# Cross-attention with normalised queries and keys, then a ternary-weight feed-forward block

A Trainium2 kernel in raw Bass, and a series of changes to it. Each change is traced through the code, then its result is given.

`attention_block` walks the batch in `PAIRS` of two members, and each pair in `UNITS` steps of `G` = 4 heads for one member. The PE multiplies bf16 high and low halves through `product`. ScalarE, VectorE and GpSimd split operands, normalise and form the softmax, and the sync queue loads, transposes and stores. The two banks of `shared_ps` rotate over a numbered list of uses, ordered by `shared_done` and `shared_free`. For the query norm, ScalarE and GpSimd place squares in `qsq_split`, `query_squares` sums them with `ones`, and `query_scale` raises `qvar` to the power -0.5; the same bytes later hold `yT`. `ffn_block` then runs on the stored rows, and explicit semaphores order every engine.

## The inputs

The reference program's inputs, by name, type and shape:

~~~text
x: float32 [32, 100, 512]
ctx_1024: float32 [32, 361, 256]
g_xattn: float32 [1]
g_ffn: float32 [1]
L0_xattn_Wq: float32 [512, 2048]
L0_xattn_Wk: float32 [256, 2048]
L0_xattn_Wv: float32 [256, 2048]
L0_xattn_Wo: float32 [2048, 512]
L0_xattn_gq: float32 [128]
L0_xattn_gk: float32 [128]
L0_ffn_w_gate: float32 [2048, 512]
L0_ffn_w_up: float32 [2048, 512]
L0_ffn_w_down: float32 [512, 2048]
~~~

## The kernel

This version passes the check below. Parts that the changes do not touch are left out, as marked.

~~~python
import concourse.bass as bass
from concourse import mybir
from contextlib import ExitStack
F32 = mybir.dt.float32
BF16 = mybir.dt.bfloat16
ALU = mybir.AluOpType
ACT = mybir.ActivationFunctionType
AX_X = mybir.AxisListType.X
EPS = 1e-5
ROUND = 1.5 * 2.0 ** 23
QMAX = 127.0
def started(value):
    return not isinstance(value, int) or value > 0
def product(pe, out, w_hi, w_lo, m_hi, m_lo, first, last):
    pe.matmul(out, w_hi, m_hi, start=first, stop=False)
    pe.matmul(out, w_hi, m_lo, start=False, stop=False)
    return pe.matmul(out, w_lo, m_hi, start=False, stop=last)
def attention_block(nc, x, ctx, g_xattn, wq, wk, wv, wo, gq, gk, x1, wk_split, wq_split, w_scale, w_ffn, w_tern):
    B, SQ, DM = x.shape
    _, SK, DC = ctx.shape
    D = gq.shape[0]
    INNER = wq.shape[1]
    H = INNER // D
    P = 128
    PAIRS = B // 2
    QT = 2 * SQ
    G = 4
    NG = H // G
    UNITS = 2 * NG
    CM = DM // P
    CC = DC // P
    KVT = -(-SK // P)
    KV = [min(P, SK - t * P) for t in range(KVT)]
    SKP = SK + SK % 2
    SKF = KVT * P
    SQR = -(-SQ // 16) * 16
    PAD = -(-(P - SQ) // 16) * 16
    NT = DM // P
    TWO = 2
    QD = G // TWO
    YB = NT // TWO
    PIECE = INNER // 2
    MATRICES, W_COLS = w_ffn.shape[0] // P, w_ffn.shape[1]
    CHUNKS = 16
    CHUNK = W_COLS // CHUNKS
    SUM_PAIR, TERN_PAIR = 1, 8
    assert (TERN_PAIR - SUM_PAIR - 1) * UNITS >= MATRICES * CHUNKS <= (PAIRS - 1 - TERN_PAIR) * UNITS
    ctx_rows = ctx.rearrange("b s d -> (b s) d")
    x_rows = x.rearrange("b s d -> (b s) d")
    def shared_uses(first, last):
        order = []
        if first:
            order += [("x", 0), ("x", 1)]
            for u in (UNITS - 3, UNITS - 1):
                order += [("q", u, k) for k in range(QD)] + [("qss", u)]
            order += [("m", UNITS, 0), ("m", UNITS, 1)]
        for u in [] if first else range(1, UNITS, 2):
            v = u + 1
# ... lines 59 to 73 left out
    def has_keys(u, last):
        return u + 2 < UNITS or not last
    def has_scores(u, last):
        return u + 1 < UNITS or not last
    def has_mixed(u, last):
        return u < UNITS or not last
    def more_queries(u, last):
        return u % 2 == 1 and ((u + 3) // 2 < NG or not last)
    AT_FIRST = {k: n for n, k in enumerate(shared_uses(True, False))}
    AT_LOOP = {k: n for n, k in enumerate(shared_uses(False, False))}
    AT_LAST = {k: n for n, k in enumerate(shared_uses(False, True))}
    USES = len(AT_LOOP)
    assert USES % 2 == 0
    def use(i, key):
        if isinstance(i, int) and i < 0:
            return AT_FIRST[key], AT_FIRST[key] % 2
        last = isinstance(i, int) and i == PAIRS - 1
        k = (AT_LAST if last else AT_LOOP)[key] + len(AT_FIRST)
        return i * USES + k, k % 2
    def unit(i, u):
        return i * UNITS + u
    def sum_chunk_of(i, u):
        n = (i - SUM_PAIR) * UNITS + u - 1
        return n if 0 <= n < MATRICES * CHUNKS else None
    def tern_chunk_of(i, u):
        n = (i - TERN_PAIR) * UNITS + u - 1
        return n if 0 <= n < MATRICES * CHUNKS else None
    def head(i, u, h):
        return i * (UNITS * G) + (u * G + h)
    def tile(i, u, t):
        return i * (UNITS * KVT) + (u * KVT + t)
    def keys_turned(i, u):
        return i * (UNITS // 2 * KVT * 16) + (u // 2 + 1) * (KVT * 16)
    def probs_turned(i, u):
        return i * (UNITS // 2 * 32) + (u // 2 + 1) * 32
    with ExitStack() as stack:
        def sb(name, shape, dt):
            return stack.enter_context(nc.sbuf_tensor(name, shape, dt))
        def sem(name):
            return stack.enter_context(nc.semaphore(name))
# ... lines 114 to 116 left out
        wo_hi, wo_lo = sb("wo_hi", [P, H, DM], BF16), sb("wo_lo", [P, H, DM], BF16)
        early = sb("early", [P, 3 * PIECE], F32)
        prob = early[0:SQ, 0:2 * G * SK].rearrange("p (b h s) -> p b h s", b=2, h=G)
        pT = sb("pT", [P, 2, QD, 2, TWO, KVT, SQR], BF16)
        uT = sb("uT", [P, 2, CC, G, QT], BF16)
        uT_hi, uT_lo = uT[:, 0, :, :, :], uT[:, 1, :, :, :]
        lent_p = pT[:, :, :, :, :, :, :].rearrange("p b k a h t q -> p (b k a h t q)").bitcast(F32)
        lent_u = uT[:, :, :, :, :].rearrange("p a c h q -> p (a c h q)").bitcast(F32)
        slots = [early[:, k * PIECE:(k + 1) * PIECE] for k in range(3)]
        slots += [lent_p[:, k * PIECE:(k + 1) * PIECE] for k in range(2)] + [lent_u[:, 0:PIECE]]
        STAGES = len(slots)
        khat, ksq = sb("khat", [P, 2, G * D], F32), sb("ksq", [P, 2, G * D], F32)
        ctx_early = khat[:, :, :].rearrange("p a n -> p (a n)")[:, 0:KVT * DC].rearrange("p (t d) -> p t d", t=KVT)
        ksplit = sb("ksplit", [P, KVT, 2, G * D], BF16)
        kT = sb("kT", [P, 2, 2, G, SKF], BF16)
        ctx_raw = sb("ctx_raw", [P, KVT, DC], F32)
        nat = sb("nat", [P, 2, 2, KVT, 2, DC], BF16)
        ctxT = sb("ctxT", [P, 2, 2, CC, SKF], BF16)
        xin = sb("xin", [SQ, 2, DM], F32)
        xT_hi, xT_lo = sb("xT_hi", [P, CM, QT], BF16), sb("xT_lo", [P, CM, QT], BF16)
        qT_hi, qT_lo = sb("qT_hi", [P, 2, G, QT], BF16), sb("qT_lo", [P, 2, G, QT], BF16)
        qsq, qsq_split = sb("qsq", [P, TWO, QT], F32), sb("qsq_split", [P, 2 * G * QT + PAD], BF16)
        qsq_hi, qsq_lo = (qsq_split[:, a * G * QT:(a + 1) * G * QT].rearrange("p (h q) -> p h q", h=G)
                          for a in range(2))
        psplit = sb("psplit", [SQR, QD, 2, TWO, SKF], BF16)
        oT_hi, oT_lo = sb("oT_hi", [P, G, QT], BF16), sb("oT_lo", [P, G, QT], BF16)
        assert NT == G
        yT = qsq_split[:, 0:2 * G * QT].bitcast(F32).rearrange("p (m q) -> p m q", m=NT)
        xres = sb("xres", [SQ, 2, DM], F32)
        w_raw, w_out = sb("w_raw", [P, CHUNK], F32), sb("w_out", [P, CHUNK], BF16)
        w_abs, w_part = sb("w_abs", [P, MATRICES, CHUNKS], F32), sb("w_part", [P, MATRICES], F32)
        w_ones, w_inv = early[:, 2 * G * SK:2 * G * SK + P], sb("w_inv", [P, MATRICES], F32)
        ident, ones = sb("ident", [P, P], F32), sb("ones", [P, 2], BF16)
        minus_half, zeros = sb("minus_half", [P, 2 * G], F32), sb("zeros", [P, P], BF16)
        g_row = sb("g_row", [P, 3], F32)
        gqk, gate = sb("gqk", [P, 1], F32), sb("gate", [P, 1], F32)
        ln_st, ln_mv = sb("ln_st", [SQ, 2, 6], F32), sb("ln_mv", [SQ, 2, 2], F32)
        ln_var, ln_rstd = sb("ln_var", [SQ, 2], F32), sb("ln_rstd", [SQ, 2], F32)
        kss, kvar, krs = (sb(n, [P, 2, G], F32) for n in ("kss", "kvar", "krs"))
        qvar, qrs = sb("qvar", [SQ, 2 * G], F32), sb("qrs", [SQ, 2, 2 * G], F32)
        nmax, nbias = sb("nmax", [SQ, 2, G], F32), sb("nbias", [SQ, 2, G], F32)
        den, rden = sb("den", [SQ, 2, G], F32), sb("rden", [SQ, 2, G], F32)
        def bank(name):
            return stack.enter_context(nc.psum_tensor(name, [P, 512], F32))
        keys_ps = [bank(f"keys_ps{n}") for n in range(2)]
        score_ps = [bank(f"score_ps{n}") for n in range(2)]
        shared_ps = [bank(f"shared_ps{n}") for n in range(2)]
        y_ps = [bank(f"y_ps{n}") for n in range(YB)]
        w_in = [sem(f"w_in{n}") for n in range(STAGES)]
        w_hi_done, w_lo_done = sem("w_hi_done"), sem("w_lo_done")
        consts_ready, ident_zero, small_in = sem("consts_ready"), sem("ident_zero"), sem("small_in")
        gqk_ready, gate_ready = sem("gqk_ready"), sem("gate_ready")
        ctx_in = [sem(f"ctx_in{b}") for b in range(2)]
        x_in = [sem(f"x_in{b}") for b in range(2)]
        xres_in = [sem(f"xres_in{b}") for b in range(2)]
        x1_out = [sem(f"x1_out{b}") for b in range(2)]
        nat_hi_done, nat_ready, nat_zero = sem("nat_hi_done"), sem("nat_ready"), sem("nat_zero")
        ctxT_in = [sem(f"ctxT_in{b}") for b in range(2)]
        ln_st_done, ln_mv_done = sem("ln_st_done"), sem("ln_mv_done")
        ln_var_done, ln_rstd_done, xhat_ready = sem("ln_var_done"), sem("ln_rstd_done"), sem("xhat_ready")
        keys_done, ksq_done, kss_done = sem("keys_done"), sem("ksq_done"), sem("kss_done")
        kvar_done, krs_done, khat_done = sem("kvar_done"), sem("krs_done"), sem("khat_done")
        k_hi_done, k_lo_done = sem("k_hi_done"), sem("k_lo_done")
        kT_in = [sem(f"kT_in{b}") for b in range(2)]
        scored, nmax_done, nbias_done = sem("scored"), sem("nmax_done"), sem("nbias_done")
        exp_done, rden_done = sem("exp_done"), sem("rden_done")
        p_hi_done, p_lo_done = sem("p_hi_done"), sem("p_lo_done")
        pT_in = [sem(f"pT_in{b}") for b in range(2)]
        shared_done, shared_free = sem("shared_done"), sem("shared_free")
        xT_hi_done, u_hi_done = sem("xT_hi_done"), sem("u_hi_done")
        q_hi_done, q_sq_done, o_hi_done = sem("q_hi_done"), sem("q_sq_done"), sem("o_hi_done")
        q_sqhi_done, q_sqlo_done, sq_zero = sem("q_sqhi_done"), sem("q_sqlo_done"), sem("sq_zero")
        qrs_done, y_done, y_free, p_zero = sem("qrs_done"), sem("y_done"), sem("y_free"), sem("p_zero")
        y_turned, y_added = sem("y_turned"), sem("y_added")
        w_raw_in, w_summed, w_ones_ready, w_part_done, w_total_done = (
            sem(n) for n in ("w_raw_in", "w_summed", "w_ones_ready", "w_part_done", "w_total_done"))
        w_scale_done, w_inv_done, w_scaled, w_clipped, w_rounded, w_tern_out, w_tern_in = (
            sem(n) for n in ("w_scale_done", "w_inv_done", "w_scaled", "w_clipped", "w_rounded", "w_tern_out", "w_tern_in"))
        pieces = []
        for w, hi, lo, n in ((wk, wk_hi, wk_lo, CC), (wq, wq_hi, wq_lo, CM), (wv, wv_hi, wv_lo, CC)):
            for c in range(n):
                for cols in (slice(a, a + PIECE) for a in range(0, INNER, PIECE)):
                    pieces.append((w[c * P:(c + 1) * P, cols], hi[:, c, cols], lo[:, c, cols]))
            if hi is wk_hi:
                WK_PIECES = len(pieces)
            if hi is wq_hi:
                WQ_PIECES = len(pieces)
        wo_heads = wo.rearrange("(h p) n -> p h n", p=P)
        PER = PIECE // DM
        for h in range(0, H, PER):
            pieces.append((wo_heads[:, h:h + PER, :], wo_hi[:, h:h + PER, :], wo_lo[:, h:h + PER, :]))
        def staged(n, like):
            s = slots[n % STAGES]
            return s if len(like.shape) == 2 else s.rearrange("p (h n) -> p h n", h=PER)
        block = stack.enter_context(nc.Block())
        @block.sync
        def _(sp):
# ... lines 214 to 231 left out
            def load_x(j, b, dst, s):
                sp.dma_start(dst[:, b, :], x_rows[bass.ds((j * 2 + b) * SQ, SQ), :]).then_inc(s[b], 16)
            def store(i, b):
                sp.wait_ge(y_added, i * 2 + (b + 2))
                sp.dma_start(x1[bass.ds((i * 2 + b) * SQ, SQ), :], xres[:, b, :]).then_inc(x1_out[b], 16)
# ... lines 237 to 243 left out
            def turn_probs(i, u, k):
                b = u % 2
                sp.wait_ge(p_lo_done, head(i, u, (k + 1) * TWO))
                sp.dma_start_transpose(pT[:, b, k, :, :, :, :].rearrange("p a h t q -> p (a h t) q"),
                                       psplit[:, k, :, :, :].rearrange("q a h s -> q (a h s)")
                                       ).then_inc(pT_in[b], 16)
            load_ctx(0, 0, ctx_raw), load_ctx(0, 1, ctx_early)
            for b in range(2):
                load_x(0, b, xin, x_in)
            for n, (src, hi, lo) in enumerate(pieces):
                if n == STAGES:
                    sp.wait_ge(nat_zero, 1)
                    turn_ctx(0, 0, 0), turn_ctx(0, 1, 0)
                if n >= STAGES:
                    sp.wait_ge(w_lo_done, n - STAGES + 1)
                sp.dma_start(staged(n, hi), src).then_inc(w_in[n % STAGES], 16)
                if n == WQ_PIECES + STAGES - 1:
                    for u in (UNITS, UNITS + 1):
# ... lines 262 to 268 left out
            def chunk_at(n):
                return slice(n // CHUNKS * P, (n // CHUNKS + 1) * P), slice(n % CHUNKS * CHUNK, (n % CHUNKS + 1) * CHUNK)
            def load_chunk(i, u):
                n, m = sum_chunk_of(i, u), tern_chunk_of(i, u)
# ... lines 273 to 281 left out
            def store_chunk(i, u):
                m = tern_chunk_of(i, u)
                if m is not None:
                    rows, cols = chunk_at(m)
                    sp.wait_ge(w_rounded, m + 1)
                    sp.dma_start(w_tern[rows, cols], w_out[:, :]).then_inc(w_tern_out, 16)
            def load_ternary(u):
# ... lines 289 to 293 left out
                for m, part, parts in {4: ((0, 0, 4),), 5: ((0, 1, 4),), 6: ((0, 2, 4), (0, 3, 4), (1, 0, 4)),
                                       7: ((1, 1, 4), (1, 2, 4), (1, 3, 4)), 8: ((2, 0, 2), (2, 1, 2))}.get(u, ()):
                    if m == 2 and part == 0:
                        sp.wait_ge(keys_done, tile(PAIRS - 1, UNITS - 1, KVT - 1) + 1)
                    cols = slice(part * (W_COLS // parts), (part + 1) * (W_COLS // parts))
                    dst = gate_up[:, m, cols] if m < 2 else down[:, cols]
                    sp.dma_start(dst, w_tern[m * P:(m + 1) * P, cols]).then_inc(w_tern_in, 16)
# ... lines 301 to 336 left out
        def _(eng):
            pe = nc.tensor
            def shared_bank(i, key):
                n, k = use(i, key)
                if started(n - 1):
                    eng.wait_ge(shared_free, n - 1)
                return shared_ps[k]
            def keys(i, u, t):
# ... lines 345 to 348 left out
                if started(n - 1):
                    eng.wait_ge(khat_done, n - 1)
                cols = slice(t * P, t * P + KV[t])
                for c in range(CC):
                    last = product(pe, keys_ps[(u + t) % 2][0:KV[t], :], ctxT[:, b, 0, c, cols], ctxT[:, b, 1, c, cols],
                                   wk_hi[:, c, hg * G * D:(hg + 1) * G * D], wk_lo[:, c, hg * G * D:(hg + 1) * G * D],
                                   c == 0, c == CC - 1)
                last.then_inc(keys_done, 1)
            def scores(i, u, h):
# ... lines 358 to 361 left out
                if started(n - 1):
                    eng.wait_ge(exp_done, n - 1)
                qs = slice(b * SQ, (b + 1) * SQ)
                product(pe, score_ps[h % 2][0:SQ, 0:SK], qT_hi[:, g, h, qs], qT_lo[:, g, h, qs],
                        kT[:, b, 0, h, 0:SK], kT[:, b, 1, h, 0:SK], True, True).then_inc(scored, 1)
            def mixed(i, u, c, par):
                v = u % UNITS
                b, r = v % 2, par if u < UNITS else 1 - par
                ps = shared_bank(i, ("m", u, c))
                if c == 0:
                    eng.wait_ge(nat_ready, ((i + u // UNITS) * 2 + b + 1) * KVT)
                    eng.wait_ge(pT_in[b], probs_turned(i, u))
                for t in range(KVT):
                    cols, rows = slice(c * P, (c + 1) * P), slice(0, KV[t])
                    last = product(pe, ps[:, 0:G * SQ], nat[rows, r, b, t, 0, cols], nat[rows, r, b, t, 1, cols],
                                   pT[rows, b, :, 0, :, t, 0:SQ], pT[rows, b, :, 1, :, t, 0:SQ], t == 0, t == KVT - 1)
                last.then_inc(shared_done, 1)
            def turn_x(i, b):
                ps = shared_bank(i, ("x", b))
                eng.wait_ge(xhat_ready, (i + 1) * 2 + b + 1)
                for c in range(CM):
                    last = pe.transpose(ps[:, c * SQ:(c + 1) * SQ], xin[:, b, c * P:(c + 1) * P], ident[0:SQ, 0:SQ])
                last.then_inc(shared_done, 1)
            def queries(i, u, k):
                hg = (u + 3) // 2
                ps = shared_bank(i, ("q", u, k))
                if hg == NG and k == 0:
                    eng.wait_ge(shared_free, use(i, ("x", 1))[0] + 1)
                for j in range(TWO):
                    h = hg % NG * G + k * TWO + j
                    for c in range(CM):
                        last = product(pe, ps[:, j * QT:(j + 1) * QT], wq_hi[:, c, h * D:(h + 1) * D],
                                       wq_lo[:, c, h * D:(h + 1) * D], xT_hi[:, c, :], xT_lo[:, c, :],
                                       c == 0, c == CM - 1)
                last.then_inc(shared_done, 1)
            def query_squares(i, u):
                ps = shared_bank(i, ("qss", u))
                eng.wait_ge(q_sqlo_done, i * (NG * QD) + ((u + 3) // 2 + 1) * QD)
                for b in range(2):
                    for h in range(G):
                        out, hi, lo = ps[:, b * G + h:b * G + h + 1], h * QT + b * SQ, (G + h) * QT + b * SQ
                        pe.matmul(out, qsq_split[:, hi:hi + P], ones[:, 0:1], start=True, stop=False)
                        last = pe.matmul(out, qsq_split[:, lo:lo + P], ones[:, 0:1], start=False, stop=True)
                last.then_inc(shared_done, 1)
            def heads_out(i, u, k):
                hg = (u - 2) // 2
                ps = shared_bank(i, ("o", u, k))
                if k == 0:
                    eng.wait_ge(shared_free, use(i, ("m", u - 1, CC - 1))[0] + 1)
                for j in range(TWO):
                    h = k * TWO + j
                    cols = slice((hg * G + h) * D, (hg * G + h + 1) * D)
                    for c in range(CC):
                        last = product(pe, ps[:, j * QT:(j + 1) * QT], wv_hi[:, c, cols], wv_lo[:, c, cols],
                                       uT_hi[:, c, h, :], uT_lo[:, c, h, :], c == 0, c == CC - 1)
                last.then_inc(shared_done, 1)
            def project(i, u, m):
                hg = (u - 2) // 2
                out = y_ps[m // TWO][:, m % TWO * QT:(m % TWO + 1) * QT]
                if hg == 0 and m % TWO == 0:
                    eng.wait_ge(y_added, i * 2 + 1)
                    if i == TERN_PAIR - 1:
                        eng.wait_ge(w_scale_done, 1)
                    pe.matmul(y_ps[m // TWO][:, 0:TWO * QT], zeros[:, :], wk_hi[:, 0, 0:TWO * QT],
                              start=True, stop=False)
                for h in range(G):
                    if m == 0 and h % TWO == 0:
                        eng.wait_ge(shared_free, use(i, ("o", u, h // TWO))[0] + 1)
                    last = product(pe, out, wo_hi[:, hg * G + h, m * P:(m + 1) * P],
                                   wo_lo[:, hg * G + h, m * P:(m + 1) * P], oT_hi[:, h, :], oT_lo[:, h, :],
                                   False, hg == NG - 1 and h == G - 1 and m % TWO == TWO - 1)
                if hg == NG - 1 and m % TWO == TWO - 1:
                    last.then_inc(y_done, 1)
            def turn_y(i, b):
                eng.wait_ge(y_free, (i + 1) * YB)
                for m in range(NT):
                    last = pe.transpose(y_ps[b][0:SQ, m * P:(m + 1) * P], yT[:, m, b * SQ:(b + 1) * SQ], ident[:, :])
                last.then_inc(y_turned, 1)
            def weight_totals(i):
                eng.wait_ge(w_ones_ready, 1)
                eng.wait_ge(w_part_done, 1)
                eng.wait_ge(y_added, i * 2 + 1)
                pe.matmul(y_ps[0][:, 0:MATRICES], w_ones[:, :], w_part[:, :], start=True,
                          stop=True).then_inc(w_total_done, 1)
            def first_turn(i, u):
                keys(i, u + 2, 0), keys(i, u + 2, 1)
                scores(i, u + 1, 0), scores(i, u + 1, 1)
                keys(i, u + 2, 2)
                scores(i, u + 1, 2), scores(i, u + 1, 3)
                mixed(i, u, 0, 1), mixed(i, u, 1, 1)
# ... lines 452 to 517 left out
        def _(eng):
            act = nc.scalar
            def copy(out, in_):
                return act.activation(out, in_, ACT.Copy)
            def keys_square(i, u, t):
                eng.wait_ge(keys_done, tile(i, u, t) + 1)
                act.activation(ksq[0:KV[t], (u + t) % 2, :], keys_ps[(u + t) % 2][0:KV[t], :],
                               ACT.Square).then_inc(ksq_done, 1)
            def keys_hi(i, u, t):
                eng.wait_ge(khat_done, tile(i, u, t) + 1)
                if t == 0 and started(unit(i, u)):
                    eng.wait_ge(kT_in[1 - u % 2], keys_turned(i, u - 1))
                copy(ksplit[0:KV[t], t, 0, :], khat[0:KV[t], (u + t) % 2, :]).then_inc(k_hi_done, 1)
            def softmax_exp(i, u, h):
                v = u % UNITS
                b, r = v % 2, v % 2 * G + h
                eng.wait_ge(nbias_done, head(i, u, h) + 1)
                act.activation(prob[:, b, h, :], score_ps[h % 2][0:SQ, 0:SK], ACT.Exp, bias=nbias[:, b, h:h + 1],
                               scale=qrs[:, v // 2 % 2, r:r + 1], accum_out=den[:, b, h:h + 1]).then_inc(exp_done, 1)
# ... lines 537 to 543 left out
            def mixed_hi(i, u, c):
                n, k = use(i, ("m", u, c))
                eng.wait_ge(shared_done, n + 1)
                copy(uT_hi[:, c, :, (u % 2) * SQ:(u % 2 + 1) * SQ],
                     shared_ps[k][:, 0:G * SQ].rearrange("p (h q) -> p h q", h=G)).then_inc(u_hi_done, 1)
            def turn_x_hi(i, b):
                n, k = use(i, ("x", b))
                eng.wait_ge(shared_done, n + 1)
                copy(xT_hi[:, :, b * SQ:(b + 1) * SQ],
                     shared_ps[k][:, 0:CM * SQ].rearrange("p (c q) -> p c q", c=CM)).then_inc(xT_hi_done, 1)
            def queries_square(i, u, k):
# ... lines 555 to 557 left out
                if started(i * (NG * QD) + (u + 3) // 2 * QD + k):
                    eng.wait_ge(q_sqlo_done, i * (NG * QD) + (u + 3) // 2 * QD + k)
                act.activation(qsq[:, :, :], ps, ACT.Square).then_inc(q_sq_done, 1)
                act.activation(qsq_hi[:, heads, :], ps, ACT.Square).then_inc(q_sqhi_done, 1)
            def queries_hi(i, u, k):
                n, p = use(i, ("q", u, k))
                g, heads = (u + 3) // 2 % 2, slice(k * TWO, (k + 1) * TWO)
                eng.wait_ge(shared_done, n + 1)
                ps = shared_ps[p][:, 0:TWO * QT].rearrange("p (h q) -> p h q", h=TWO)
                act.activation(qT_hi[:, g, heads, :], ps, ACT.Copy, scale=gqk[:, 0:1]).then_inc(q_hi_done, 1)
            def heads_out_hi(i, u, k):
                n, p = use(i, ("o", u, k))
                eng.wait_ge(shared_done, n + 1)
                copy(oT_hi[:, k * TWO:(k + 1) * TWO, :],
                     shared_ps[p][:, 0:TWO * QT].rearrange("p (h q) -> p h q", h=TWO)).then_inc(o_hi_done, 1)
            def weight_chunk(i, u):
                n, m = sum_chunk_of(i, u), tern_chunk_of(i, u)
# ... lines 575 to 663 left out
            def weights_hi(first, end):
                for n in range(first, end):
                    src, hi, lo = pieces[n]
                    eng.wait_ge(w_in[n % STAGES], 16 * (n // STAGES + 1))
                    copy(hi, staged(n, hi)).then_inc(w_hi_done, 1)
            weights_hi(0, WK_PIECES)
            eng.wait_ge(gqk_ready, 1)
# ... lines 671 to 688 left out
        def _(eng):
            dve = nc.vector
            def low(out, in_, hi):
                return dve.tensor_tensor(out, in_, hi, ALU.subtract)
            def sum_keys(i, u, t):
                k = (u + t) % 2
                eng.wait_ge(ksq_done, tile(i, u, t) + 1)
                dve.tensor_reduce(kss[0:KV[t], k, :], ksq[0:KV[t], k, :].rearrange("p (h d) -> p h d", h=G),
                                  AX_X, ALU.add).then_inc(kss_done, 1)
# ... lines 698 to 706 left out
            def row_max(i, u, h):
                b = u % 2
                eng.wait_ge(scored, head(i, u, h) + 1)
                dve.tensor_reduce(nmax[:, b, h:h + 1], score_ps[h % 2][0:SQ, 0:SK], AX_X, ALU.max,
                                  negate=True).then_inc(nmax_done, 1)
            def row_bias(i, u, h):
                v = u % UNITS
# ... lines 714 to 719 left out
            def row_sum(i, u, h):
                b = u % 2
                eng.wait_ge(exp_done, head(i, u, h) + 1)
                dve.reciprocal(rden[:, b, h:h + 1], den[:, b, h:h + 1]).then_inc(rden_done, 1)
            def probs_lo(i, u, h):
                b = u % 2
                eng.wait_ge(p_hi_done, head(i, u, h) + 1)
                dve.scalar_tensor_tensor(out=psplit[0:SQ, h // TWO, 1, h % TWO, 0:SK], in0=prob[:, b, h, :],
                                         scalar=rden[:, b, h:h + 1], in1=psplit[0:SQ, h // TWO, 0, h % TWO, 0:SK],
                                         op0=ALU.mult, op1=ALU.subtract).then_inc(p_lo_done, 1)
            def mixed_lo(i, u, c):
                n, k = use(i, ("m", u, c))
                eng.wait_ge(u_hi_done, i * (UNITS * CC) + (u * CC + c + 1))
                cols = slice((u % 2) * SQ, (u % 2 + 1) * SQ)
                low(uT_lo[:, c, :, cols], shared_ps[k][:, 0:G * SQ].rearrange("p (h q) -> p h q", h=G),
                    uT_hi[:, c, :, cols]).then_inc(shared_free, 1)
# ... lines 736 to 741 left out
            def x_stats(i, b):
                eng.wait_ge(x_in[b], (i + 2) * 16)
                dve.bn_stats(ln_st[:, b, :], xin[:, b, :]).then_inc(ln_st_done, 1)
                eng.wait_ge(ln_st_done, (i + 1) * 2 + b + 1)
                dve.bn_aggr(ln_mv[:, b, :], ln_st[:, b, :]).then_inc(ln_mv_done, 1)
            def layernorm(i, b):
                eng.wait_ge(ln_rstd_done, (i + 1) * 2 + b + 1)
                dve.tensor_scalar(xin[:, b, :], xin[:, b, :], ln_mv[:, b, 0:1], ln_rstd[:, b:b + 1],
                                  ALU.subtract, ALU.mult).then_inc(xhat_ready, 1)
# ... lines 751 to 771 left out
            def project_out(i, k):
                eng.wait_ge(y_done, i * YB + k + 1)
                dve.tensor_copy(yT[:, k * TWO:(k + 1) * TWO, :],
                                y_ps[k][:, 0:TWO * QT].rearrange("p (h q) -> p h q", h=TWO)).then_inc(y_free, 1)
            def residual(i, b):
                eng.wait_ge(y_turned, i * 2 + (b + 1))
# ... lines 778 to 781 left out
            def weight_sums():
                eng.wait_ge(w_summed, MATRICES * CHUNKS)
                dve.tensor_reduce(w_part[:, :], w_abs[:, :, :], AX_X, ALU.add).then_inc(w_part_done, 1)
# ... lines 785 to 888 left out
            def weights_lo(first, end):
                for n in range(first, end):
                    src, hi, lo = pieces[n]
                    eng.wait_ge(w_hi_done, n + 1)
                    low(lo, staged(n, hi), hi).then_inc(w_lo_done, 1)
            weights_lo(0, WK_PIECES)
            eng.wait_ge(nat_ready, 2 * KVT)
# ... lines 896 to 917 left out
        def _(eng):
            pool = nc.gpsimd
            def key_scale(i, u, t):
                k, n = (u + t) % 2, tile(i, u, t)
                eng.wait_ge(kss_done, n + 1)
                pool.tensor_scalar(kvar[0:KV[t], k, :], kss[0:KV[t], k, :], 1.0 / D, EPS,
                                   ALU.mult, ALU.add).then_inc(kvar_done, 1)
                eng.wait_ge(kvar_done, n + 1)
                pool.tensor_tensor(krs[0:KV[t], k, :], kvar[0:KV[t], k, :], minus_half[0:KV[t], 0:G],
                                   ALU.pow).then_inc(krs_done, 1)
            def keys_lo(i, u, t):
                eng.wait_ge(k_hi_done, tile(i, u, t) + 1)
                pool.tensor_tensor(ksplit[0:KV[t], t, 1, :], khat[0:KV[t], (u + t) % 2, :], ksplit[0:KV[t], t, 0, :],
                                   ALU.subtract).then_inc(k_lo_done, 1)
            def query_squares_lo(i, u, k):
                heads = slice(k * TWO, (k + 1) * TWO)
                n = i * (NG * QD) + ((u + 3) // 2 * QD + k + 1)
                eng.wait_ge(q_sq_done, n)
                eng.wait_ge(q_sqhi_done, n)
                pool.tensor_tensor(qsq_lo[:, heads, :], qsq[:, :, :], qsq_hi[:, heads, :],
                                   ALU.subtract).then_inc(q_sqlo_done, 1)
            def query_scale(i, u):
                n, k = use(i, ("qss", u))
                eng.wait_ge(shared_free, n + 1)
                pool.tensor_tensor(qrs[:, (u + 3) // 2 % 2, :], qvar[:, :], minus_half[0:SQ, 0:2 * G],
                                   ALU.pow).then_inc(qrs_done, 1)
            def deviation(i, b):
                n = (i + 1) * 2 + b + 1
                eng.wait_ge(ln_mv_done, n)
                pool.tensor_scalar(ln_var[:, b:b + 1], ln_mv[:, b, 1:2], EPS, None,
                                   ALU.add).then_inc(ln_var_done, 1)
                eng.wait_ge(ln_var_done, n)
                pool.tensor_tensor(ln_rstd[:, b:b + 1], ln_var[:, b:b + 1], minus_half[0:SQ, 0:1],
                                   ALU.pow).then_inc(ln_rstd_done, 1)
            def split_ctx(j, b, t, par, raw):
                n = (j * 2 + b) * KVT + t
                if t == 0:
                    eng.wait_ge(ctx_in[b], (j + 1) * 32)
                    if not (isinstance(j, int) and j == 0):
                        eng.wait_ge(shared_done, use(j - 1, ("m", 1, CC - 1))[0] + 1)
                pool.tensor_copy(nat[0:KV[t], par, b, t, 0, :], raw[0:KV[t], t, :]).then_inc(nat_hi_done, 1)
                eng.wait_ge(nat_hi_done, n + 1)
                pool.tensor_tensor(nat[0:KV[t], par, b, t, 1, :], raw[0:KV[t], t, :], nat[0:KV[t], par, b, t, 0, :],
                                   ALU.subtract).then_inc(nat_ready, 1)
            def round_chunk(i, u):
                m = tern_chunk_of(i, u)
                if (i, u) == (SUM_PAIR, 1):
                    eng.wait_ge(w_lo_done, len(pieces))
                    pool.memset(w_ones[:, :], 1.0).then_inc(w_ones_ready, 1)
                if m is not None:
                    eng.wait_ge(w_scaled, m + 1)
                    pool.tensor_scalar(w_raw[:, :], w_raw[:, :], ROUND + 1.0, ROUND - 1.0,
                                       ALU.min, ALU.max).then_inc(w_clipped, 1)
                    if m > 0:
                        eng.wait_ge(w_tern_out, m * 16)
                    eng.wait_ge(w_clipped, m + 1)
                    pool.tensor_scalar(w_out[:, :], w_raw[:, :], -ROUND, 1.0, ALU.add, ALU.mult).then_inc(w_rounded, 1)
            def first_turn(i, u):
                key_scale(i, u + 2, 0), key_scale(i, u + 2, 1), keys_lo(i, u + 2, 0)
                key_scale(i, u + 2, 2), keys_lo(i, u + 2, 1), keys_lo(i, u + 2, 2)
            def two_turns(i, u):
# ... lines 979 to 1006 left out
                    split_ctx(i + 1, b, 1, 1 - par, ctx_raw)
                if kv:
                    key_scale(i, v + 2, 2)
                if u == 1 and not last:
                    deviation(i, 0)
                if kv:
                    keys_lo(i, v + 2, 1), keys_lo(i, v + 2, 2)
                round_chunk(i, v)
                if new_ctx:
                    split_ctx(i + 1, b, 2, 1 - par, ctx_raw)
            pool.memset(ident[:, :], 0.0).then_inc(ident_zero, 1)
            pool.memset(ones[:, :], 1.0).then_inc(consts_ready, 1)
            pool.memset(minus_half[:, :], -0.5).then_inc(consts_ready, 1)
            pool.memset(ksplit[:, KVT - 1, :, :], 0.0).then_inc(consts_ready, 1)
            pool.memset(nat[:, :, :, KVT - 1, :, :], 0.0).then_inc(nat_zero, 1)
            eng.wait_ge(nat_zero, 1)
            eng.wait_ge(ident_zero, 1)
            pool.affine_select(out=ident[:, :], in_=ident[:, :], compare_op=ALU.not_equal, fill=1.0, base=0,
                               pattern=[[-1, P]], channel_multiplier=1).then_inc(consts_ready, 1)
            pool.memset(zeros[:, :], 0.0).then_inc(p_zero, 1)
            pool.memset(psplit[:, :, :, :, :], 0.0).then_inc(p_zero, 1)
            pool.memset(qsq_split[:, 2 * G * QT:], 0.0).then_inc(sq_zero, 1)
            eng.wait_ge(sq_zero, 1)
            eng.wait_ge(p_zero, 2)
            eng.wait_ge(consts_ready, 4)
            eng.sem_inc(consts_ready, 2)
            for b, raw in enumerate((ctx_raw, ctx_early)):
                for t in range(KVT):
                    split_ctx(0, b, t, 0, raw)
            deviation(-1, 0), deviation(-1, 1)
            for u in range(UNITS, UNITS + 2):
                key_scale(-1, u, 0), key_scale(-1, u, 1), keys_lo(-1, u, 0)
                key_scale(-1, u, 2), keys_lo(-1, u, 1), keys_lo(-1, u, 2)
            for u in (UNITS - 3, UNITS - 1):
                query_squares_lo(-1, u, 0), query_squares_lo(-1, u, 1)
                query_scale(-1, u)
            first_turn(-1, UNITS)
            for i in range(PAIRS):
                for u in range(1, UNITS, 2):
                    two_turns(i, u)
def ffn_block(nc, x1, g_ffn, wk_split, wq_split, wscale, out):
    TOK, DM = x1.shape
    P = 128
    F = wq_split.shape[3]
    TILES = TOK // P
    CM, FT = DM // P, F // P
    CH = 512
    FC = F // CH
    OB = CH // P
    HB = 2 * OB
    HG = FT // HB
    HALF = HB * P
    assert TOK % P == 0 and TILES % 2 == 1 and TILES > 5 and HG == 2
    TURNS = (TILES - 5) // 2
    with ExitStack() as stack:
        def sb(name, shape, dt):
            return stack.enter_context(nc.sbuf_tensor(name, shape, dt))
        def sem(name):
            return stack.enter_context(nc.semaphore(name))
# ... lines 1066 to 1084 left out
        def bank(name, dt=F32):
            return stack.enter_context(nc.psum_tensor(name, [P, 2048 // mybir.dt.size(dt)], dt))
# ... lines 1087 to 1103 left out
        def steps(eng, step):
            for t in range(TILES):
                step(t, t % 2, TILES - 1 - t)
# ... lines 1107 to 1109 left out
            def load(t, s, dst, done):
                sp.dma_start(dst[:, s, :], x1[bass.ds(t * P, P), :]).then_inc(done[s], 16)
            def turn_x(t, s):
                sp.wait_ge(xq_cast, t + 1)
                sp.sem_inc(sp_passed, 1)
                sp.dma_start_transpose(xqT[:, s, :, :], xqb[:, :]).then_inc(xqT_in[s], 16)
            def turn_hidden(t, s, a):
                sp.wait_ge(hq_cast, t * 2 + (a + 1))
                sp.sem_inc(sp_passed, 1)
                sp.dma_start_transpose(hT[:, s, a * HB:(a + 1) * HB, :],
                                       hq[:, s, a * HALF:(a + 1) * HALF]).then_inc(hT_in[s][a], 16)
            def load_x(t, s):
                sp.wait_ge(xq_done, t - 1)
                load(t, s, xin, xin_in)
            def load_residual(t, s):
                sp.wait_ge(out_done[s], (t - s) * 8 + 16 * s)
                load(t, s, xres, xres_in)
# ... lines 1127 to 1154 left out
        def _(eng):
            pool = nc.gpsimd
            pool.memset(minus_half[:, :], -0.5).then_inc(consts_ready, 1)
            eng.wait_ge(consts_ready, 1)
            def deviation(t):
                eng.wait_ge(mv_done, t + 1)
                eng.sem_inc(pool_passed, 1)
                pool.tensor_scalar(var[:, :], mv[:, 1:2], EPS, None, ALU.add).then_inc(var_done, 1)
                eng.wait_ge(var_done, t + 1)
                pool.tensor_tensor(rstd[:, :], var[:, :], minus_half[:, :], ALU.pow).then_inc(rstd_done, 1)
            def step(t, s, ahead):
                if ahead >= 4:
                    deviation(t + 4)
# ... lines 1168 to 1171 left out
        def _(eng):
            pe = nc.tensor
            def gate_up(t, s):
                eng.wait_ge(xqT_in[s], (t - s) * 8 + 16)
# ... lines 1176 to 1190 left out
            def step(t, s, ahead):
                if ahead >= 2:
                    gate_up(t + 2, s)
                down(t, s)
# ... lines 1195 to 1204 left out
            def cast_x(t, s):
                eng.wait_ge(xq_done, t + 1)
                act.activation(xqb[:, :], xq[:, :], ACT.Copy, bias=-ROUND).then_inc(xq_cast, 1)
# ... lines 1208 to 1215 left out
            def quantise(t, s, a):
                cols = slice(a * HALF, (a + 1) * HALF)
                eng.wait_ge(hinv_done, t + 1)
                act.activation(hid[:, s, cols], hid[:, s, cols], ACT.Copy, bias=ROUND,
                               scale=hinv[:, s:s + 1]).then_inc(hq_done, 1)
# ... lines 1221 to 1261 left out
        def _(eng):
# ... lines 1263 to 1269 left out
            def x_quant(t, s):
# ... lines 1271 to 1274 left out
                dve.tensor_reduce(xmax[:, :], xin[:, s, :], AX_X, ALU.max,
                                  apply_absolute_value=True).then_inc(xmax_done, 1)
                eng.wait_ge(xmax_done, t + 1)
                dve.tensor_scalar(xstep[:, :], xmax[:, :], EPS, 1.0 / QMAX, ALU.max, ALU.mult).then_inc(xstep_done, 1)
# ... lines 1279 to 1285 left out
            def hidden(t, s):
# ... lines 1287 to 1289 left out
                for f in range(FC):
# ... lines 1291 to 1296 left out
                    dve.tensor_reduce(hmaxs[:, f:f + 1], hid[:, s, cols], AX_X, ALU.max,
                                      apply_absolute_value=True).then_inc(hmaxs_done, 1)
            def hidden_scale(t, s):
                eng.wait_ge(hmaxs_done, (t + 1) * FC)
# ... lines 1301 to 1306 left out
            def down_scale(t, s):
                dve.tensor_scalar(ds[:, s:s + 1], hstep[:, s:s + 1], gdown[:, 0:1], None, ALU.mult).then_inc(ds_done, 1)
# ... lines 1309 to 1341 left out
def build(nc, x, ctx, g_xattn, g_ffn, wq, wk, wv, wo, gq, gk, w_ffn, out):
    B, SQ, DM = x.shape
    P, INNER = 128, wq.shape[1]
    x1 = nc.dram_tensor("x1_rows", [B * SQ, DM], F32, kind="Internal").ap()
    w_tern = nc.dram_tensor("w_tern", list(w_ffn.shape), BF16, kind="Internal").ap()
    with ExitStack() as stack:
        wk_split = stack.enter_context(nc.sbuf_tensor("wk_split", [P, 2, wk.shape[0] // P, INNER], BF16))
        wq_split = stack.enter_context(nc.sbuf_tensor("wq_split", [P, 2, wq.shape[0] // P, INNER], BF16))
        w_scale = stack.enter_context(nc.sbuf_tensor("w_scale", [P, w_ffn.shape[0] // P], F32))
        attention_block(nc, x, ctx, g_xattn, wq, wk, wv, wo, gq, gk, x1, wk_split, wq_split, w_scale, w_ffn, w_tern)
        ffn_block(nc, x1, g_ffn, wk_split, wq_split, w_scale, out.rearrange("b s d -> (b s) d"))
_INS = ["x", "ctx_1024", "g_xattn", "g_ffn", "L0_xattn_Wq", "L0_xattn_Wk", "L0_xattn_Wv", "L0_xattn_Wo",
        "L0_xattn_gq", "L0_xattn_gk"]
_FFN = ["L0_ffn_w_gate", "L0_ffn_w_up", "L0_ffn_w_down"]
def kernel(**inputs):
# ... lines 1357 to 1361 left out
    for name in _INS:
        a = np.ascontiguousarray(inputs[name])
        arrays[f"in_{name}"] = a
        args.append(nc.dram_tensor(f"in_{name}", a.shape, mybir.dt.from_np(a.dtype), kind="ExternalInput").ap())
# ... lines 1366 to 1368 left out
    args.append(nc.dram_tensor("in_ffn", w.shape, mybir.dt.from_np(w.dtype), kind="ExternalInput").ap())
    out = nc.dram_tensor("out", inputs["x"].shape, F32, kind="ExternalOutput").ap()
# ... lines 1371 to 1374 left out
~~~

## The check

Each version is built for the chip and then run in the instruction-level simulator with its race detector on. The run must end, and the outputs must be finite and agree with the reference within bounds. A version can fail by a data race (a PSUM bank conflict among them), a semaphore race, a deadlock, NaN or inf, wrong values, a read of memory that it has not written, or a refusal by the build. The simulator fills memory that was never written with NaN and refuses most reads of bytes that still belong to an earlier tile.

## Change 1, to the kernel above

~~~diff
--- before.py
+++ after.py
@@ -34,7 +34,6 @@
     SKP = SK + SK % 2
     SKF = KVT * P
     SQR = -(-SQ // 16) * 16
-    PAD = -(-(P - SQ) // 16) * 16
     NT = DM // P
     TWO = 2
     QD = G // TWO
@@ -135,13 +134,12 @@
         xin = sb("xin", [SQ, 2, DM], F32)
         xT_hi, xT_lo = sb("xT_hi", [P, CM, QT], BF16), sb("xT_lo", [P, CM, QT], BF16)
         qT_hi, qT_lo = sb("qT_hi", [P, 2, G, QT], BF16), sb("qT_lo", [P, 2, G, QT], BF16)
-        qsq, qsq_split = sb("qsq", [P, TWO, QT], F32), sb("qsq_split", [P, 2 * G * QT + PAD], BF16)
-        qsq_hi, qsq_lo = (qsq_split[:, a * G * QT:(a + 1) * G * QT].rearrange("p (h q) -> p h q", h=G)
-                          for a in range(2))
+        qsq, qsq_split = sb("qsq", [P, TWO, QT], F32), sb("qsq_split", [P, 2, G, QT], BF16)
+        qsq_hi, qsq_lo = qsq_split[:, 0, :, :], qsq_split[:, 1, :, :]
         psplit = sb("psplit", [SQR, QD, 2, TWO, SKF], BF16)
         oT_hi, oT_lo = sb("oT_hi", [P, G, QT], BF16), sb("oT_lo", [P, G, QT], BF16)
         assert NT == G
-        yT = qsq_split[:, 0:2 * G * QT].bitcast(F32).rearrange("p (m q) -> p m q", m=NT)
+        yT = qsq_split[:, :, :, :].rearrange("p a h q -> p (a h q)").bitcast(F32).rearrange("p (m q) -> p m q", m=NT)
         xres = sb("xres", [SQ, 2, DM], F32)
         w_raw, w_out = sb("w_raw", [P, CHUNK], F32), sb("w_out", [P, CHUNK], BF16)
         w_abs, w_part = sb("w_abs", [P, MATRICES, CHUNKS], F32), sb("w_part", [P, MATRICES], F32)
@@ -185,7 +183,7 @@
         shared_done, shared_free = sem("shared_done"), sem("shared_free")
         xT_hi_done, u_hi_done = sem("xT_hi_done"), sem("u_hi_done")
         q_hi_done, q_sq_done, o_hi_done = sem("q_hi_done"), sem("q_sq_done"), sem("o_hi_done")
-        q_sqhi_done, q_sqlo_done, sq_zero = sem("q_sqhi_done"), sem("q_sqlo_done"), sem("sq_zero")
+        q_sqhi_done, q_sqlo_done = sem("q_sqhi_done"), sem("q_sqlo_done")
         qrs_done, y_done, y_free, p_zero = sem("qrs_done"), sem("y_done"), sem("y_free"), sem("p_zero")
         y_turned, y_added = sem("y_turned"), sem("y_added")
         w_raw_in, w_summed, w_ones_ready, w_part_done, w_total_done = (
@@ -399,9 +397,9 @@
                 eng.wait_ge(q_sqlo_done, i * (NG * QD) + ((u + 3) // 2 + 1) * QD)
                 for b in range(2):
                     for h in range(G):
-                        out, hi, lo = ps[:, b * G + h:b * G + h + 1], h * QT + b * SQ, (G + h) * QT + b * SQ
-                        pe.matmul(out, qsq_split[:, hi:hi + P], ones[:, 0:1], start=True, stop=False)
-                        last = pe.matmul(out, qsq_split[:, lo:lo + P], ones[:, 0:1], start=False, stop=True)
+                        out, qs = ps[0:SQ, b * G + h:b * G + h + 1], slice(b * SQ, (b + 1) * SQ)
+                        pe.matmul(out, qsq_hi[:, h, qs], ones[:, 0:1], start=True, stop=False)
+                        last = pe.matmul(out, qsq_lo[:, h, qs], ones[:, 0:1], start=False, stop=True)
                 last.then_inc(shared_done, 1)
             def heads_out(i, u, k):
                 hg = (u - 2) // 2
@@ -1025,8 +1023,6 @@
                                pattern=[[-1, P]], channel_multiplier=1).then_inc(consts_ready, 1)
             pool.memset(zeros[:, :], 0.0).then_inc(p_zero, 1)
             pool.memset(psplit[:, :, :, :, :], 0.0).then_inc(p_zero, 1)
-            pool.memset(qsq_split[:, 2 * G * QT:], 0.0).then_inc(sq_zero, 1)
-            eng.wait_ge(sq_zero, 1)
             eng.wait_ge(p_zero, 2)
             eng.wait_ge(consts_ready, 4)
             eng.sem_inc(consts_ready, 2)
~~~

The change drops `PAD`, `sq_zero` and the tail memset, reshapes `qsq_split` to four dimensions, and has `query_squares` load `SQ` columns and write partitions `0:SQ`. Two things are to be checked: whether every later read of the `qss` result in `shared_ps` stays within partitions `0:SQ`, and whether `yT` and the slices of `qsq_hi` and `qsq_lo` address the same elements as before.

`query_squares` fills eight columns, `b * G + h` for two members and four heads, on partitions `0:SQ`, because each stationary column yields one output partition. Its result becomes `qvar`, declared `[SQ, 2 * G]`, and `query_scale` combines that with `minus_half[0:SQ, 0:2 * G]`. No row from `SQ` up has a destination. In each column the `start=True` matmul is followed at once by its `start=False` partner. The Trainium skill's page "PSUM — Partial Sum Buffer" says a first matmul clears written bits, not data, so the next column's start leaves finished sums alone.

`qsq_hi[:, h, qs]` starts at flat column `h * QT + b * SQ`, and `qsq_lo[:, h, qs]` at `(G + h) * QT + b * SQ`. Each takes `SQ` columns inside one head's `QT = 2 * SQ`. The PE waits for `q_sqlo_done`, at 2 and then 4 in the prologue, two increments per head group, and GpSimd raises it only behind `q_sqhi_done`.

Flattening gives `2 * G * QT` bf16 columns, hence `G * QT` fp32, which `assert NT == G` makes `NT * QT`. `sq_zero` loses its one increment and its one wait together.

Verdict: it passes the check.

Result: the version passed the check.

## Change 2, to the kernel above

~~~diff
--- before.py
+++ after.py
@@ -135,13 +135,13 @@
         xin = sb("xin", [SQ, 2, DM], F32)
         xT_hi, xT_lo = sb("xT_hi", [P, CM, QT], BF16), sb("xT_lo", [P, CM, QT], BF16)
         qT_hi, qT_lo = sb("qT_hi", [P, 2, G, QT], BF16), sb("qT_lo", [P, 2, G, QT], BF16)
-        qsq, qsq_split = sb("qsq", [P, TWO, QT], F32), sb("qsq_split", [P, 2 * G * QT + PAD], BF16)
-        qsq_hi, qsq_lo = (qsq_split[:, a * G * QT:(a + 1) * G * QT].rearrange("p (h q) -> p h q", h=G)
-                          for a in range(2))
+        qsq, qsq_split = sb("qsq", [P, TWO, QT], F32), sb("qsq_split", [P, 2, G * QT + PAD], BF16)
+        qsq_hi, qsq_lo = (qsq_split[:, a, 0:G * QT].rearrange("p (h q) -> p h q", h=G) for a in range(2))
         psplit = sb("psplit", [SQR, QD, 2, TWO, SKF], BF16)
         oT_hi, oT_lo = sb("oT_hi", [P, G, QT], BF16), sb("oT_lo", [P, G, QT], BF16)
         assert NT == G
-        yT = qsq_split[:, 0:2 * G * QT].bitcast(F32).rearrange("p (m q) -> p m q", m=NT)
+        yT = qsq_split[:, :, :].rearrange("p a n -> p (a n)").bitcast(F32)[:, 0:NT * QT].rearrange(
+            "p (m q) -> p m q", m=NT)
         xres = sb("xres", [SQ, 2, DM], F32)
         w_raw, w_out = sb("w_raw", [P, CHUNK], F32), sb("w_out", [P, CHUNK], BF16)
         w_abs, w_part = sb("w_abs", [P, MATRICES, CHUNKS], F32), sb("w_part", [P, MATRICES], F32)
@@ -399,9 +399,9 @@
                 eng.wait_ge(q_sqlo_done, i * (NG * QD) + ((u + 3) // 2 + 1) * QD)
                 for b in range(2):
                     for h in range(G):
-                        out, hi, lo = ps[:, b * G + h:b * G + h + 1], h * QT + b * SQ, (G + h) * QT + b * SQ
-                        pe.matmul(out, qsq_split[:, hi:hi + P], ones[:, 0:1], start=True, stop=False)
-                        last = pe.matmul(out, qsq_split[:, lo:lo + P], ones[:, 0:1], start=False, stop=True)
+                        out, qs = ps[:, b * G + h:b * G + h + 1], slice(h * QT + b * SQ, h * QT + b * SQ + P)
+                        pe.matmul(out, qsq_split[:, 0, qs], ones[:, 0:1], start=True, stop=False)
+                        last = pe.matmul(out, qsq_split[:, 1, qs], ones[:, 0:1], start=False, stop=True)
                 last.then_inc(shared_done, 1)
             def heads_out(i, u, k):
                 hg = (u - 2) // 2
@@ -1025,7 +1025,7 @@
                                pattern=[[-1, P]], channel_multiplier=1).then_inc(consts_ready, 1)
             pool.memset(zeros[:, :], 0.0).then_inc(p_zero, 1)
             pool.memset(psplit[:, :, :, :, :], 0.0).then_inc(p_zero, 1)
-            pool.memset(qsq_split[:, 2 * G * QT:], 0.0).then_inc(sq_zero, 1)
+            pool.memset(qsq_split[:, :, G * QT:], 0.0).then_inc(sq_zero, 1)
             eng.wait_ge(sq_zero, 1)
             eng.wait_ge(p_zero, 2)
             eng.wait_ge(consts_ready, 4)
~~~

The change gives each half of `qsq_split` its own `PAD` columns, zeroes both, and lays `yT` over the flattened buffer from its start. Two things are to be checked: whether each window `qs` in `query_squares` stays inside its half on written bytes, and whether the bytes `yT` shares with the first pad are ordered against those matmuls and leave the rows read for `qvar` unaffected.

The furthest window in a half is `h` = 3, `b` = 1, from `3 * QT + SQ` to `4 * QT - SQ + P`. `PAD` is at least `P - SQ`, so it ends inside the half. Its last `P - SQ` columns are pad, zeroed once at the start.

`yT` takes fp32 columns `0:NT * QT` of the flattened buffer, which are bf16 columns `0:2 * G * QT`. The first pad begins at bf16 column `G * QT`, fp32 column `2 * QT`, where block `m` = 2 of `yT` begins. `project_out(i, 1)` therefore writes fp32 results over it. In `qsq_split`, ScalarE and GpSimd later rewrite only `qsq_hi` and `qsq_lo`, never a pad.

In pair 1, `project` waits for `y_added` at 3, behind pair 0's `project_out`. The assert on `TERN_PAIR` forces at least ten pairs, so later `query_squares` follow. They read the pad as bf16: the low half of an fp32 word is mantissa bits, and about one pattern in 256 has an all-ones exponent, nearly always NaN. NaN thus enters the stationary operand. It reaches only output rows from `SQ` up, outside `qvar`'s `SQ` rows, so a chip's kept values would be unharmed; the check fails on the NaN itself.

Verdict: it produces NaN or inf.

Result: the version produced NaN or inf.

~~~text
NonfiniteError: qsq_split has 9 nan elements, 0.054931640625%
~~~

## Change 3, to the kernel above

~~~diff
--- before.py
+++ after.py
@@ -399,9 +399,9 @@
                 eng.wait_ge(q_sqlo_done, i * (NG * QD) + ((u + 3) // 2 + 1) * QD)
                 for b in range(2):
                     for h in range(G):
-                        out, hi, lo = ps[:, b * G + h:b * G + h + 1], h * QT + b * SQ, (G + h) * QT + b * SQ
-                        pe.matmul(out, qsq_split[:, hi:hi + P], ones[:, 0:1], start=True, stop=False)
-                        last = pe.matmul(out, qsq_split[:, lo:lo + P], ones[:, 0:1], start=False, stop=True)
+                        out, qs = ps[0:SQ, b * G + h:b * G + h + 1], slice(b * SQ, (b + 1) * SQ)
+                        pe.matmul(out, qsq_hi[:, h, qs], ones[:, 0:1], start=True, stop=False)
+                        last = pe.matmul(out, qsq_lo[:, h, qs], ones[:, 0:1], start=False, stop=True)
                 last.then_inc(shared_done, 1)
             def heads_out(i, u, k):
                 hg = (u - 2) // 2
~~~

The change makes the matmuls in `query_squares` take `SQ` columns of `qsq_hi` and `qsq_lo` and write partitions `0:SQ`, leaving the padded `qsq_split` and its memset in place. Two things are to be checked: whether the new slices name the squares of the same head and batch as before, and whether every reader of the `qss` result in `shared_ps` needs only partitions `0:SQ`.

`qsq_hi` is columns `0:G * QT` of `qsq_split` viewed as `G` heads of `QT`, and `qsq_lo` is the next `G * QT`. `qsq_hi[:, h, qs]` therefore starts at `h * QT + b * SQ` and `qsq_lo[:, h, qs]` at `(G + h) * QT + b * SQ`, the printed `hi` and `lo` offsets. With `SQ` columns each slice stays inside its head, since `QT = 2 * SQ`. The wait on `q_sqlo_done` covers `QD` = 2 increments per group, and GpSimd gives each one only after `q_sqhi_done`, so both halves are written. The pad keeps its memset, with one `sq_zero` increment and one wait, and these matmuls do not touch it.

The result goes to `qvar`, which has `SQ` partitions, and `query_scale` reads it beside `minus_half[0:SQ, 0:2 * G]`. Rows from `SQ` up keep an earlier use's data. They cannot leak into a later sum: `queries`, `mixed` and `heads_out` pass a true `first` at `c == 0` or `t == 0` and write `ps[:, ...]`. The Trainium skill's page "PSUM — Partial Sum Buffer" says such a matmul clears the written bits in every quadrant it writes and overwrites.

Verdict: it passes the check.

Result: the version passed the check.
